# A change to a kernel

A Trainium2 kernel in Tile. Each change is traced through the code before it is run; then its result is given, and at the end why.

## The inputs

The reference program's inputs, by name, type and shape:

~~~text
x: float32 [2708, 128]
adj: float32 [2708, 2708]
L0_gnn_W: float32 [128, 128]
L0_gnn_b: float32 [128]
L1_gnn_W: float32 [128, 128]
L1_gnn_a: float32 [1, 256]
L2_gnn_weight: float32 [128, 128]
L2_gnn_bias: float32 [128]
L3_gnn_node_weight: float32 [256, 128]
L3_gnn_node_bias: float32 [128]
L3_gnn_edge_weight: float32 [128, 128]
L3_gnn_edge_bias: float32 [128]
~~~

## The kernel

This version passes the check below. Parts that the changes do not touch are left out, as marked.

~~~python
import itertools
import math
from contextlib import ExitStack, contextmanager, nullcontext
import concourse.bass as bass
import concourse.tile as tile
from concourse import mybir
from concourse.masks import make_identity
from concourse._compat import with_exitstack
F32 = mybir.dt.float32
F16 = mybir.dt.float16
BF16 = mybir.dt.bfloat16
F32R = mybir.dt.float32r
I32 = mybir.dt.int32
AF = mybir.ActivationFunctionType
ALU = mybir.AluOpType
AX = mybir.AxisListType
N = 2708
F = 128
P = 128
NT = (N + P - 1) // P
NP = NT * P
BW = 512
NB = (N + BW - 1) // BW
KH = NT // 2
HALF = N // 2
SAMPLES = (1, 2, 3)
NS = len(SAMPLES) * P
CAP = 126
FIRST = NS // P
GM = 26
SENTINEL = 1.0e29
EMPTY = -1.0e5
RC_MAX = 10.0
MAXNORM = 1.0 - 0.004
MIN_NORM = 1e-15
MIN_NORM2 = 1e-30
LN_EPS = 1e-5
ATANH_MAX = 0.5 * math.log((1.0 + MAXNORM) / (1.0 - MAXNORM))
def rows(t):
    return min(P, N - t * P)
def width(b):
    return min(BW, N - b * BW)
def tiles(b):
    return range(b * (BW // P), min(NT, (b + 1) * (BW // P)))
# ... lines 45 to 62 left out
):
    nc = tc.nc
    const = ctx.enter_context(tc.tile_pool(name="const", bufs=1))
    col = ctx.enter_context(tc.tile_pool(name="col", bufs=1))
    psum = ctx.enter_context(tc.tile_pool(name="psum", bufs=1, space=bass.MemoryType.PSUM))
    ident = const.tile([P, P], F32, tag="ident", name="ident")
    make_identity(nc, ident)
    ones = const.tile([P, P], F32, tag="ones", name="ones")
    nc.gpsimd.memset(ones, 1.0)
    mean_w = const.tile([P, P], F32, tag="mean_w", name="mean_w")
    nc.gpsimd.memset(mean_w, 1.0 / F)
    centre_w = const.tile([P, P], F32, tag="centre_w", name="centre_w")
    nc.gpsimd.tensor_sub(centre_w, ident, mean_w)
    eps_c = const.tile([P, 1], F32, tag="eps", name="eps_c")
    nc.gpsimd.memset(eps_c, LN_EPS)
    one_c = const.tile([P, 1], F32, tag="one", name="one_c")
    nc.gpsimd.memset(one_c, 1.0)
    ones_b = const.tile([P, P], BF16, tag="ones_b", name="ones_b")
    nc.gpsimd.memset(ones_b, 1.0)
    upper = const.tile([P, P], BF16, tag="upper", name="upper")
# ... lines 83 to 86 left out
    iota_i = const.tile([P, P], I32, tag="iota_i", name="iota_i")
    def iota(name, n, base, step, channel, dt=F32):
        nc.gpsimd.iota(iota_i[:, :n], pattern=[[step, n]], base=base, channel_multiplier=channel)
        t = const.tile([P, n], dt, tag=name, name=name)
        nc.gpsimd.tensor_copy(t, iota_i[:, :n])
        return t
# ... lines 93 to 97 left out
    valid = const.tile([P, NT], F32, tag="valid", name="valid")
    nc.gpsimd.tensor_scalar(valid, node_z, 0.0, None, op0=ALU.is_lt)
    pad_big = const.tile([P, NT], F32, tag="pad_big", name="pad_big")
    nc.gpsimd.tensor_scalar(pad_big, node_z, 0.0, None, op0=ALU.is_ge)
    nc.gpsimd.tensor_scalar(pad_big, pad_big, 1.0e30, None, op0=ALU.mult)
    sel = const.tile([P, 4], BF16, tag="sel", name="sel")
    nc.gpsimd.memset(sel, 0.0)
    behind = const.tile([P, 2], F32, tag="behind", name="behind")
# ... lines 106 to 110 left out
    neg_sum = const.tile([P, NB * NB], F32, tag="neg_sum", name="neg_sum")
    nc.gpsimd.memset(neg_sum, 0.0)
    row_sum = const.tile([P, NT], F32, tag="row_sum", name="row_sum")
    x = const.tile([P, NP], F32, tag="x", name="x")
    nc.gpsimd.memset(x[:, N:], 0.0)
    def load_const(src, shape, name):
        t = const.tile(shape, F32, tag=name, name=name)
        nc.scalar.dma_start(out=t, in_=src)
        return t
# ... lines 120 to 122 left out
    w1ext = const.tile([P, F + 2], F32, tag="w1ext", name="w1ext")
# ... lines 124 to 126 left out
    w2T_s, b2_s, b3n_s, b3e_s = (const.tile([P, F], F32, tag=n, name=n) for n in ("w2T_s", "b2_s", "b3n_s", "b3e_s"))
    w3_s = const.tile([P, 3 * F], F32, tag="w3_s", name="w3_s")
    def load_later():
        nc.scalar.dma_start(out=w2T_s, in_=w2T)
        nc.scalar.dma_start(out=b2_s, in_=b2.partition_broadcast(P))
        nc.scalar.dma_start(out=w3_s[:, :F], in_=w3e)
        nc.scalar.dma_start(out=w3_s[:, F : 2 * F], in_=w3n[:F, :])
        nc.scalar.dma_start(out=w3_s[:, 2 * F :], in_=w3n[F:, :])
        nc.scalar.dma_start(out=b3n_s, in_=b3n.partition_broadcast(P))
        nc.scalar.dma_start(out=b3e_s, in_=b3e.partition_broadcast(P))
    def centre(w, n, name):
        m = const.tile([P, n], F32, tag=name, name=name)
        nc.vector.tensor_reduce(m, w, AX.X, ALU.add)
        nc.vector.tensor_scalar(m, m, 1.0 / F, None, op0=ALU.mult)
        nc.vector.tensor_tensor(w, w, m.unsqueeze(2).to_broadcast([P, n, F]), op=ALU.subtract)
    centre(w0T_s.unsqueeze(1), 1, "w0_m")
    def acc_tile(b, name):
        return psum.tile([P, BW], F32, tag=f"acc{b}", name=name)
    def ps_tile(name):
        return psum.tile([P, BW], F32, tag="ps", name=name, bufs=2)
    pools = {}
    PE, ACT, DVE = mybir.EngineType.PE, mybir.EngineType.Activation, mybir.EngineType.DVE
    latest = {}
    @contextmanager
    def queued(*engines):
        traced = nc.cur_bb.bb.instructions
        n = len(traced)
        with ExitStack() as st:
            for e in engines:
                if e in latest:
                    st.enter_context(tc.issue_after(latest[e]))
            yield
        for i in traced[n:]:
            if i.engine in engines:
                latest[i.engine] = i
    def big_tile(tag, name, node_major=True, bufs=1):
        shape = [P, NT, F] if node_major else [P, NP]
        return pools["big"].tile(shape, F32, tag=tag, name=name, bufs=bufs)
    def bslice(b):
        return slice(b * BW, b * BW + width(b))
    def stream_pool():
        return tc.tile_pool(name="stream", bufs=3)
    def a_row(pool, k):
        t = pool.tile([P, N], F32, tag="as", name=f"as{k}")
        nc.sync.dma_start(out=t[: rows(k), :], in_=adjT[k * P : k * P + rows(k), :])
        return t
    def column_sums(dst, sq, b, w_col):
        for t in tiles(b):
            o = t * P - b * BW
            nc.tensor.matmul(dst[:, t : t + 1], lhsT=sq[:, o : o + P], rhs=w_col, start=True, stop=True)
    def square_block(src, b, name):
        sq = pools["blk"].tile([P, BW], F32, tag="sq", name=name)
        w = width(b)
        if w % P:
            nc.gpsimd.memset(sq[:, w : len(tiles(b)) * P], 0.0)
        nc.scalar.activation(sq[:, :w], src, AF.Square)
        return sq
    def bcast_block(src, b, name):
        ps = ps_tile(name)
        for t in tiles(b):
            o = t * P - b * BW
            nc.tensor.transpose(ps[:, o : o + P], src[:, t : t + 1].to_broadcast([P, P]), ident)
        return ps
    def spread(ps, src, b):
        for i, t in enumerate(tiles(b)):
            nc.tensor.transpose(ps[:, i * P : (i + 1) * P], src[:, i : i + 1].to_broadcast([P, P]), ident)
        return ps
    def group_sums(st, at, sq, b, w_cols):
        for i in range(len(tiles(b))):
            nc.tensor.matmul(
                st[32 * i : 32 * i + 32, at : at + P],
                lhsT=w_cols[:, :32],
                rhs=sq[:, i * P : (i + 1) * P],
                start=True,
                stop=True,
            )
    def three_terms(two, r, rest, term, begun=False):
        n = r.shape[0]
        for i, dst in enumerate((rest, two)):
            src = rest if i else r
            if i or not begun:
                nc.vector.tensor_copy(term, src)
            nc.vector.scalar_tensor_tensor(dst, term, behind[:n, i : i + 1], src, op0=ALU.mult, op1=ALU.add)
    def group_spread(ps, two, b):
        n = 32 * len(tiles(b))
        for i in range(len(tiles(b))):
            nc.tensor.matmul(
                ps[:, i * P : (i + 1) * P],
                lhsT=sel[:n, i : i + 1].to_broadcast([n, P]),
                rhs=two,
                start=True,
                stop=True,
            )
        return ps
    def norm_wide(pv, s, b, out, sq, r):
        w = width(b)
        nc.scalar.activation(sq[:, :w], s, AF.Square)
        nc.tensor.matmul(pv[:, :w], lhsT=mean_w, rhs=sq[:, :w], start=True, stop=True)
        nc.scalar.activation(r[:, :w], pv[:, :w], AF.Sqrt, bias=eps_c)
        nc.vector.reciprocal(r[:, :w], r[:, :w])
        nc.vector.tensor_mul(out, s, r[:, :w])
# ... lines 228 to 241 left out
    def layernorm(s, emit=None):
# ... lines 243 to 250 left out
        rstd = col.tile([P, NT], F32, tag="rstd", name="rstd")
# ... lines 252 to 260 left out
    def c_tile(name, n=NT):
        return col.tile([P, n], F32, tag=name, name=name)
    def clipped_norm(name, src, n=NT):
        t = c_tile(name, n)
        nc.vector.tensor_scalar(t, src, MIN_NORM2, None, op0=ALU.max)
        nc.scalar.activation(t, t, AF.Sqrt)
        return t
    def proj_scale(name, norm, n=NT):
        t = c_tile(name, n)
        nc.vector.tensor_scalar(t, norm, MAXNORM, None, op0=ALU.max)
        nc.vector.reciprocal(t, t)
        nc.vector.tensor_scalar(t, t, MAXNORM, None, op0=ALU.mult)
        return t
# ... lines 274 to 293 left out
    def divided(name, a, b, n=NT):
        t = c_tile(name, n)
        nc.vector.reciprocal(t, b)
        nc.vector.tensor_mul(t, a, t)
        return t
    def multiplied(name, a, b, n=NT):
        t = c_tile(name, n)
        nc.vector.tensor_mul(t, a, b)
        return t
    y = const.tile([P, F], F32, tag="y", name="y")
    y2 = c_tile("y2", 1)
    bsum = const.tile([P, F], F32, tag="bsum", name="bsum")
    w2ext = const.tile([P, F + 1], F32, tag="w2ext", name="w2ext")
    curved = []
    def prepare_rest():
        ysq = const.tile([P, F], F32, tag="ysq", name="ysq")
# ... lines 310 to 324 left out
    def dense_attention(u_sb, xw_d, rc, w_row, w_col):
        with tc.tile_pool(name="l1", bufs=2) as lp, tc.tile_pool(name="slices", bufs=NT) as slp:
# ... lines 327 to 331 left out
            def leaky_exp(t):
                nc.vector.scalar_tensor_tensor(t, t, 0.01, t, op0=ALU.mult, op1=ALU.max)
                nc.scalar.activation(t, t, AF.Exp)
            def prepare(i):
                b, j = steps[i]
                w, jw = width(b), rows(j)
                if j == 0:
# ... lines 339 to 342 left out
                    rb[b] = lp.tile([P, BW], F32, tag="rb", name=f"rb{b}")
# ... lines 344 to 348 left out
                d = lp.tile([P, NT, P], F32, tag="den", name=f"den{i}")
# ... lines 350 to 353 left out
                dt = lp.tile([P, BW], F32, tag="den_t", name=f"den_t{i}")
# ... lines 355 to 357 left out
            def numerator(i):
# ... lines 359 to 362 left out
                for k in range(NT):
                    kw = rows(k)
                    if j == 0:
                        slices[k] = slp.tile([P, BW], F32, tag="sl", name=f"sl{b}_{k}")
# ... lines 367 to 370 left out
                att = lp.tile([P, BW], F32, tag="att", name=f"att{i}")
                inv = lp.tile([P, BW], F32, tag="inv", name=f"inv{i}")
# ... lines 373 to 380 left out
            def aggregate(i, att):
# ... lines 382 to 388 left out
                if j == NT - 1:
                    ut = lp.tile([P, BW], F32, tag="ut", name=f"ut{b}", bufs=1)
# ... lines 391 to 406 left out
    def general_rest(u_sb):
        with stream_pool() as sp, tc.tile_pool(name="l3", bufs=1) as l3:
# ... lines 409 to 432 left out
            def evict_mx(t0, m, ps):
                nc.vector.tensor_copy(mx[:, t0 : t0 + m, :], ps)
                nc.scalar.activation(tmp[:, t0 : t0 + m, :], ps, AF.Square)
# ... lines 436 to 520 left out
            nd = [l3.tile([P, NT, 3, F], BF16, tag=f"nd{n}", name=f"nd{n}") for n in range(n_mask)]
            def evict_p(t0, m, ps):
                nc.vector.tensor_copy(edge[:, t0 : t0 + m, :], ps[:, :, :F])
                for n in range(n_mask):
                    rest = pools["blk"].tile([P, F], F32, tag="rest", name=f"rest{t0}_{n}", bufs=3)
                    for u in range(m):
                        part = ps[:, u, (n + 1) * F : (n + 2) * F]
                        dst = nd[n][:, t0 + u]
                        nc.scalar.copy(dst[:, 0, :], part)
                        nc.vector.tensor_sub(rest, part, dst[:, 0, :])
                        nc.scalar.copy(dst[:, 1, :], rest)
                        nc.vector.tensor_sub(dst[:, 2, :], rest, dst[:, 1, :])
            node_major_products(w3_s, 3 * F, evict_p)
            acc = [acc_tile(b, f"a3_{b}") for b in range(NB)]
            for k in range(NT):
# ... lines 536 to 538 left out
                for n in range(n_mask):
                    m = l3.tile([P, N], BF16, tag=f"mask{n}", name=f"mask{n}_{k}", bufs=1)
                    op = ALU.is_lt if n else ALU.is_gt
                    nc.vector.tensor_scalar(m[:kw, :], at[:kw, :], 0.0, None, op0=op)
                    masks.append(m)
                dg = pools["blk"].tile([P, P], F32, tag="dg", name=f"dg{k}")
# ... lines 545 to 575 left out
    e1_l, e2_l, gj_l, occ_l = (col.tile([P, GM], F32, tag=n, name=n) for n in ("e1_l", "e2_l", "gj_l", "occ_l"))
    inval = col.tile([P, GM], F32, tag="inval", name="inval")
    row_i = col.tile([P, 2, GM], I32, tag="row_i", name="row_i")
    xw_i = col.tile([P, GM], I32, tag="xw_i", name="xw_i")
    flag_i = col.tile([1, 1], I32, tag="flag_i", name="flag_i")
    v = col.tile([P, GM + 1], F32, tag="v", name="v")
    sc = col.tile([P, GM], F32, tag="sc", name="sc")
    bi = col.tile([P, GM], F32, tag="bi", name="bi")
    def group_matrix(dst, g):
        pg = ps_tile(f"gb{g}")
        nc.tensor.transpose(pg[:, :P], gj_l[:, g : g + 1].to_broadcast([P, P]), ident)
        nc.scalar.activation(dst[:, g, 2:], pg[:, 2:P], AF.Relu, scale=sc[:, g : g + 1], bias=bi[:, g : g + 1])
    rc = col.tile([P, NT, 2], F32, tag="rc", name="rc")
    rcl = col.tile([P, 2, NT], F32, tag="rcl", name="rcl")
    cmp_v = col.tile([P, 2, NT], F32, tag="cmp_v", name="cmp_v")
    samples = col.tile([P, NS], F32, tag="samples", name="samples")
    w_first = samples.rearrange("p (g j) -> p g j", j=P)
    counts = col.tile([P, 2, NS], BF16, tag="counts", name="counts")
    nc.gpsimd.memset(counts, 0.0)
    counted = col.tile([P, 2, NT + 1], F32, tag="counted", name="counted")
    nc.gpsimd.memset(counted[:, :, 0:1], 0.0)
    xw = const.tile([P, NT, F], F32, tag="xw", name="xw")
# ... lines 598 to 602 left out
    def prepare_finish():
        pw = ps_tile("pw")
        nc.tensor.matmul(pw[:, :2], lhsT=w1T_s, rhs=a1_s, start=True, stop=True)
        nc.vector.tensor_copy(w1ext[:, F : F + 2], pw[:, :2])
        centre(w1ext[:, :F].unsqueeze(1), 1, "w1_m")
        pb0 = ps_tile("pb0")
        nc.tensor.matmul(pb0[:, :1], lhsT=centre_w, rhs=b0_s, start=True, stop=True)
        nc.vector.tensor_copy(b0_s, pb0[:, :1])
    late = ctx.enter_context(tc.tile_pool(name="late", bufs=1))
    q_b = late.tile([P, NP], F32, tag="q_b", name="q_b")
    ut = late.tile([P, NP], F32, tag="ut", name="ut")
    ctx_keep = ctx.enter_context(ExitStack())
    keep = ctx_keep.enter_context(tc.tile_pool(name="keep", bufs=1))
    keep.tile([P, 2, BW], F32, tag="last", name="last_0", bufs=NB - 1)
# ... lines 617 to 620 left out
        (3, 3): 1, (4, 3): 5,
        (4, 4): 2,
    }
    free_places = [6, 9, 3, 7, 10, 1, 11]
    kept = {}
    fetches = iter([(d, c) for d in range(NB - 2) for c in range(NB)])
    waiting, held = [], {}
    def fetch_next():
        while True:
            if not waiting:
                waiting.extend(itertools.islice(fetches, 1))
            if not waiting:
                return
            d, c = waiting[0]
            if c == NB - 1:
                t = thin_place((0, 1, 2, 0)[d], f"B{d}_{c}")
            elif free_places:
                held.setdefault(d, []).append(free_places.pop(0))
                t = big_place(held[d][-1], f"B{d}_{c}")
            else:
                return
            waiting.pop()
            kept[d, c] = fill_tile(t, d, c)
    e1 = c_tile("e1")
    e2 = c_tile("e2")
    q4 = (N - 4 * BW) // 4
    order = [0, NB - 2, NB - 1, *range(1, NB - 2)]
    steps = iter([(d, i) for d in order for i in range(len(tiles(d)))])
    sums_of = [(c, 0, BW, 32 * c, 0, 0) for c in range(4)]
    sums_of += [(4, i * q4, min(BW, (i + 1) * q4), 32 * i, 1, 0) for i in range(4)]
    sums_of += [(5, 0, width(5), 96, 1, BW - 3 * q4)]
    tot = []
    def whole_sum(n):
        if not tot:
            tot.extend(acc_tile(i, f"t1_{i}") for i in range(2))
        for d, i in itertools.islice(steps, n):
            k = tiles(d)[i]
            kw = rows(k)
            for c, a, b, o, bank, at in sums_of:
                last = nc.tensor.matmul(
                    tot[bank][o : o + 1, at : at + b - a],
                    lhsT=e1[:kw, k : k + 1],
                    rhs=kept[d, c][:kw, i, a:b],
                    start=(k == 0 and at == 0),
                    stop=(d == order[-1] and i == 3),
                    skip_group_check=True,
                )
            if i == len(tiles(d)) - 1:
                if d == NB - 2:
                    free_places.extend([4, 8, 0, 5, 2])
                elif d < NB - 2:
                    free_places.extend(held.pop(d))
                fetch_next()
        return last
    def fill_tile(t, d, c):
        w = width(c)
        k0 = d * BW
        full = width(d) // P
        nc.sync.dma_start(
            out=t[:, :full, :w],
            in_=adjT[k0 : k0 + full * P, bslice(c)].rearrange("(t p) c -> p t c", p=P),
        )
        if full < len(tiles(d)):
            nc.gpsimd.memset(t[:, full, :w], 0.0)
            nc.sync.dma_start(out=t[: N - k0 - full * P, full, :w], in_=adjT[k0 + full * P :, bslice(c)])
        return t
    def big_place(i, name):
        if i == 11:
            return ut[:, : 4 * BW].rearrange("p (t c) -> p t c", c=BW)
        return keep.tile([P, 4, BW], F32, tag=f"place{i}", name=name)
    def thin_place(i, name, nt=4):
        return keep.tile([P, nt, width(NB - 1)], F32, tag=f"thin{i}", name=name)
    with tc.tile_pool(name="tri", bufs=1) as tp:
        z = q_b.rearrange("p (t f) -> p t f", f=F)
        node_major_products(w0T_s, F, lambda t0, m, ps: nc.scalar.copy(z[:, t0 : t0 + m, :], ps))
        dcol = c_tile("dcol")
        nc.gpsimd.memset(row_sum, 0.0)
        acc = [acc_tile(b, f"a0_{b}") for b in range(NB)]
        begun = set()
        def load_tile(d, c):
            name = f"A{d}_{c}"
            if c == NB - 1 and d not in (2, 3):
                t = thin_place(min(d, d % 2 + 2), name, len(tiles(d)))
            elif d < c:
                t = tp.tile([P, 4, BW], F32, tag="up", name=name, bufs=3)
            elif d < NB - 1:
                t = big_place(places[d, c], name)
            else:
                t = keep.tile([P, 2, BW], F32, tag="last", name=name, bufs=NB - 1)
            return fill_tile(t, d, c)
# ... lines 711 to 750 left out
        def unit(c):
            for i, t in enumerate(tiles(c)):
                kw = rows(t)
                if c < NB - 2:
                    own = kept[c, c][:kw, i, i * P : i * P + kw]
                    nc.gpsimd.tensor_add(own, own, ident[:kw, :kw])
                else:
                    nc.tensor.matmul(
                        acc[c][:, i * P : i * P + kw],
# ... lines 760 to 765 left out
        def row_products(c):
            for e in range(c + 1):
                multiply(c, e, kept[c, e])
        def centred(blocks):
            for b in blocks:
                w, cs = width(b), bslice(b)
                xc = ps_tile(f"xc{b}")
                nc.tensor.matmul(xc[:, :w], lhsT=centre_w, rhs=x[:, cs], start=True, stop=True)
                nc.scalar.copy(x[:, cs], xc[:, :w])
        works = {}
        def node_span(c):
            return slice(tiles(c)[0], tiles(c)[-1] + 1)
        def last_products(c, part):
            with queued(PE):
                if part == 0 and c >= NB - 2:
                    unit(c)
                todo = [(d, k) for d in range(NB - 2, NB) if d >= c for k in tiles(d)]
                for d, k in todo[2 * part : 2 * part + 2]:
                    multiply(d, c, kept[d, c], [k])
        def degree_rows(c):
            w = width(c)
            works[c] = tp.tile([P, 4, BW], F32, tag="up", name=f"work{c}", bufs=3)
            with queued(PE):
                pd = spread(ps_tile(f"db{c}"), dcol[:, node_span(c)], c)
            with queued(ACT):
                nc.scalar.copy(works[c][:, 0, :w], pd[:, :w])
        def summed_up(c):
            w, cs = width(c), bslice(c)
            dw, s, sq = (works[c][:, i, :w] for i in range(3))
            with queued(DVE):
                nc.vector.tensor_mul(s, acc[c][:, :w], dw)
                nc.vector.scalar_tensor_tensor(s, s, b0_s, x[:, cs], op0=ALU.add, op1=ALU.add)
            with queued(ACT):
                nc.scalar.activation(sq, s, AF.Square)
        def norm_roots(c):
            w, n = width(c), 32 * len(tiles(c))
            sq, own = works[c][:, 2], works[c][:n, 3]
            pv = acc_tile(c, f"var0_{c}")
            if w % P:
                nc.gpsimd.memset(sq[:, w : len(tiles(c)) * P], 0.0)
            with queued(PE):
                group_sums(pv, 0, sq, c, mean_w)
            r, rest = own[:, :P], own[:, P : 2 * P]
            term, two = (own[:, i * P : (i + 1) * P].bitcast(BF16)[:, :P] for i in (2, 3))
            with queued(ACT):
                nc.scalar.activation(r, pv[:n, :P], AF.Ln, bias=eps_c[:n, :])
                nc.scalar.activation(term, r, AF.Exp, scale=-0.5)
                nc.scalar.activation(r, r, AF.Exp, scale=-0.5)
            with queued(DVE):
                three_terms(two, r, rest, term, True)
            works[c, "r"] = two
        def normed(c):
            w, cs = width(c), bslice(c)
            pr = acc_tile(c, f"rs0_{c}")
            with queued(PE):
                group_spread(pr, works[c, "r"], c)
            with queued(DVE):
                nc.vector.tensor_mul(x[:, cs], works[c][:, 1, :w], pr[:, :w])
        def projected(c):
            ts, span = tiles(c), node_span(c)
            for h, t0 in enumerate(range(ts[0], ts[-1] + 1, 2)):
                px = ps_tile(f"xw{t0}") if h else acc_tile(c, f"xw{t0}")
                with queued(PE):
                    for i in range(2):
                        nc.tensor.matmul(
                            px[:, i * (F + 2) : (i + 1) * (F + 2)],
                            lhsT=x[:, (t0 + i) * P : (t0 + i + 1) * P],
                            rhs=w1ext,
                            start=True,
                            stop=True,
                        )
                pv = px[:, : 2 * (F + 2)].rearrange("p (t f) -> p t f", f=F + 2)
                with queued(ACT):
                    nc.scalar.copy(rc[:, t0 : t0 + 2, :], pv[:, :, F:])
                    nc.scalar.copy(xw[:, t0 : t0 + 2, :], pv[:, :, :F])
            nc.sync.dma_start(
                out=xw_d[ts[0] * P : (ts[-1] + 1) * P, :].rearrange("(t p) f -> p t f", p=P), in_=xw[:, span, :]
            )
        def clamped(c):
            span = node_span(c)
            with queued(DVE):
                nc.vector.tensor_scalar(
                    rcl[:, :, span].rearrange("p i t -> p t i"),
                    rc[:, span, ::-1],
                    RC_MAX,
                    -RC_MAX,
                    op0=ALU.min,
                    op1=ALU.max,
                )
                nc.vector.tensor_copy(cmp_v[:, 0, span], rcl[:, 0, span])
                nc.vector.tensor_scalar(cmp_v[:, 1, span], rcl[:, 1, span], -1.0, None, op0=ALU.mult)
                if c == NB - 1:
                    for i in range(2):
                        nc.vector.tensor_add(cmp_v[:, i, span], cmp_v[:, i, span], pad_big[:, span])
            with queued(ACT):
                nc.scalar.activation(e1[:, span], rcl[:, 0, span], AF.Exp)
            if c == 0:
                ps = ps_tile("samples_ps")
                with queued(PE):
                    for q, t in enumerate(SAMPLES):
                        nc.tensor.transpose(
                            ps[:, q * P : (q + 1) * P], rcl[:, 0, t : t + 1].to_broadcast([P, P]), ident
                        )
                with queued(DVE):
                    nc.vector.tensor_copy(samples, ps[:, :NS])
                    nc.vector.memset(samples[:, 0:1], -SENTINEL)
                    nc.vector.memset(samples[:, 1:2], SENTINEL)
        def count(c, a=0, b=8):
            with queued(DVE):
                for t, i in itertools.islice(itertools.product(tiles(c), range(2)), a, b):
                    nc.vector.scalar_tensor_tensor(
                        counts[:, i, :],
                        samples,
                        cmp_v[:, i, t : t + 1],
                        counts[:, i, :],
                        op0=ALU.is_gt,
                        op1=ALU.add,
                        accum_out=counted[:, i, t + 1 : t + 2],
                    )
        def sum_rows(n):
            with queued(PE):
                return whole_sum(n)
        scaled = None
        below = xw.rearrange("p t f -> p (t f)")[:, : 4 * BW].rearrange("p (t c) -> p t c", c=BW)
        checks = {}
        def check(d, c, t):
            nt, w = len(tiles(d)), width(c)
            with tc.issue_after(rooted[0]) if rooted else nullcontext():
                checks[d, c] = nc.scalar.activation(
                    below[:, :nt, :w],
                    t[:, :nt, :w],
                    AF.Relu,
                    scale=-1.0,
                    accum_out=neg_sum[:, NB * c + d : NB * c + d + 1],
                ).ins
        rooted = []
        for c in range(NB):
            w = width(c)
            part = ut[:, : 4 * BW].rearrange("p (t c) -> p t c", c=BW)
            at = {}
            for d in range(NB):
                at[d] = load_tile(d, c)
                nt = len(tiles(d))
                if d < NB - 2:
                    check(d, c, at[d])
                    if (d, c) == (1, 0):
                        with tc.issue_after(checks[d, c]):
                            load_later()
                if d == 1:
                    with tc.issue_after(scaled) if scaled is not None else nullcontext():
                        nc.vector.tensor_add(part[:, :, :w], at[0][:, :, :w], at[1][:, :, :w])
                elif d > 1:
# ... lines 918 to 930 left out
                row_products(c - 1)
            if c == 2:
                prepare_finish()
        with tc.issue_after(scaled), tc.issue_after(rooted[0]):
            prepare_rest()
        with tc.issue_after(curved[0]):
            latest[ACT] = nc.scalar.preload_act_table_set("natural_log_exp_and_others").ins
        nc.sync.dma_start(out=diag_d, in_=bass.AP(tensor=adjT.tensor, offset=0, ap=[[N + 1, N], [1, 1]]))
        fetch_next()
        degree_rows(0)
        degree_rows(1)
        for c in range(NB - 1):
            for part in range(3):
                last_products(c, part)
                if c and part == 0:
                    norm_roots(c - 1)
                    if c > 1:
                        count(c - 2, 4, 7)
                elif c and part == 1:
                    normed(c - 1)
                    if c > 1:
                        count(c - 2, 7)
            if c:
                projected(c - 1)
                degree_rows(c + 1)
            summed_up(c)
            if c:
                clamped(c - 1)
                count(c - 1, 0, 4 if c < NB - 2 else 1)
        last_products(NB - 1, 0)
        summed_up(NB - 1)
        count(NB - 3, 1, 3)
        norm_roots(NB - 2)
        norm_roots(NB - 1)
        sum_rows(1)
        count(NB - 3, 3, 6)
        normed(NB - 2)
        sum_rows(1)
        normed(NB - 1)
        count(NB - 3, 6)
        projected(NB - 2)
        projected(NB - 1)
        sum_rows(2)
        clamped(NB - 2)
        count(NB - 2)
        clamped(NB - 1)
        count(NB - 1)
    carry0 = xw.rearrange("p t f -> p (t f)")[0:2, :]
    nc.gpsimd.memset(carry0, 0.0)
    with ctx_keep:
        with queued(ACT):
            nc.scalar.activation(e2, rcl[:, 0, :], AF.Exp, scale=0.01)
        with tc.tile_pool(name="sort", bufs=1) as st_p:
            def srt(shape, name, dt=F32, bufs=1, tag=None):
                return st_p.tile(shape, dt, tag=tag or name, name=name, bufs=bufs)
            lim = srt([P, 2, len(SAMPLES)], "lim")
            prev = srt([P, 2, len(SAMPLES)], "prev")
            below_s = [acc_tile(4 + i, f"below{i}") for i in range(2)]
            with queued(PE):
                nc.tensor.matmul(below_s[0][:, :NS], lhsT=ones_b, rhs=counts[:, 0, :], start=True, stop=True)
            for i in range(2):
                if i:
                    nc.tensor.matmul(below_s[i][:, :NS], lhsT=ones_b, rhs=counts[:, i, :], start=True, stop=True)
                for q in range(len(SAMPLES)):
                    nc.tensor.matmul(
                        below_s[i][:, NS + q : NS + q + 1],
                        lhsT=counts[:, i, q * P : (q + 1) * P],
                        rhs=ones_b[:, 0:1],
                        start=True,
                        stop=True,
                    )
            for i in range(2):
                nc.vector.tensor_scalar(
                    lim[:, i, :], below_s[i][:, NS : NS + len(SAMPLES)], float(-CAP), None, op0=ALU.add
                )
                for q in range(len(SAMPLES)):
                    junk = srt([P, NS], f"jp{i}_{q}", F16, 2, "jk")
                    nc.vector.tensor_scalar(
                        junk,
                        below_s[i][:, :NS],
                        lim[:, i, q : q + 1],
                        None,
                        op0=ALU.is_lt,
                        op1=ALU.add,
                        accum_out=prev[:, i, q : q + 1],
                    )
            nc.vector.tensor_tensor(prev[:, 0, :], prev[:, 0, :], prev[:, 1, :], op=ALU.max)
            prev_ps = ps_tile("prev_ps")
            sum_rows(2)
            with queued(PE):
                for q in range(len(SAMPLES)):
                    nc.tensor.transpose(
                        prev_ps[:, q * P : (q + 1) * P], prev[:, 0, q : q + 1].to_broadcast([P, P]), ident
                    )
            for b in range(NB):
                w, cs = width(b), bslice(b)
                sum_rows(3 if b < 2 else 1)
                with queued(PE):
                    pr = bcast_block(rcl[:, 0, :], b, f"rb{b}")
                with queued(ACT):
                    nc.scalar.activation(q_b[:, cs], pr[:, :w], AF.Exp, scale=0.99)
            prev_row = srt([P, NS], "prev_row", F16)
            nc.vector.tensor_copy(prev_row, prev_ps[:, :NS])
            nc.vector.memset(v[:, 0:1], 1.0)
            for g in range(GM):
                junk = srt([P, NS], f"jk{g}", F16, 2, "jk")
                nc.vector.tensor_scalar(
                    junk,
                    prev_row,
                    v[:, g : g + 1],
                    None,
                    op0=ALU.is_lt,
                    op1=ALU.add,
                    accum_out=v[:, g + 1 : g + 2],
                )
            terms = srt([P, 3, 2, NT], "terms", BF16)
            rest = srt([P, 2, NT], "rest")
            nc.gpsimd.tensor_copy(terms[:, 0], rcl)
            nc.gpsimd.tensor_sub(rest, rcl, terms[:, 0])
            nc.gpsimd.tensor_copy(terms[:, 1], rest)
            nc.gpsimd.tensor_sub(terms[:, 2], rest, terms[:, 1])
            upto = srt([P, 2, NT], "upto")
            nc.vector.tensor_sub(upto, counted[:, :, :NT], counted[:, :, 1:])
# ... lines 1054 to 1087 left out
                            skip_group_check=True,
                        )
                        for t in range(tb - 1):
                            first = max(t + 1, ta)
                            nc.tensor.matmul(
                                low[i, h][:, (first - ta) * GM : nn],
                                lhsT=ones_b,
                                rhs=oh[i][:, t, :].unsqueeze(1).to_broadcast([P, tb - first, GM]),
                                start=False,
                                stop=(t == tb - 2),
                                skip_group_check=True,
                            )
            lists = []
            for i in range(2):
                for n in range(3):
                    nc.vector.tensor_mul(
                        val[i][:, :, 2 + n, :], oh[i], terms[:, n, i, :].unsqueeze(2).to_broadcast(grid)
                    )
                for h, (ta, tb) in enumerate(((0, t_a), (t_a, NT))):
                    nn = (tb - ta) * GM
                    nc.vector.tensor_mul(
                        pos[i][:, ta:tb, :], low[i, h][:, :nn].rearrange("p (t g) -> p t g", g=GM), oh[i][:, ta:tb, :]
                    )
                nc.vector.tensor_reduce(slot[:, i, :], pos[i], AX.X, ALU.add)
                nc.vector.tensor_scalar(slot[:, i, :], slot[:, i, :], 2.0, None, op0=ALU.add)
                ps = ps_tile(f"list{i}")
                sum_rows(2)
                for t in range(NT):
                    if i == 0 and t in (8, 16):
                        sum_rows(1)
                    ohs = srt([P, P], f"ohs{i}_{t}", BF16, 10, "ohs")
                    nc.vector.tensor_scalar(ohs, iota_b, slot[:, i, t : t + 1], None, op0=ALU.is_equal)
                    with queued(PE):
                        nc.tensor.matmul(
                            ps[:, : 6 * GM],
                            lhsT=ohs,
                            rhs=val[i][:, t, :, :].rearrange("p n g -> p (n g)"),
                            start=(t == 0),
                            stop=(t == NT - 1),
                        )
                lists.append(ps[:, : 6 * GM].rearrange("p (n g) -> p n g", g=GM))
                li = srt([P, 6, GM], f"list_s{i}")
                nc.vector.tensor_copy(li, lists[i])
                node, value, occ = li[:, 0, :], li[:, 2, :], li[:, 5, :]
                nc.vector.scalar_tensor_tensor(node, node, float(P), li[:, 1, :], op0=ALU.mult, op1=ALU.add)
                if i == 0:
                    for h in range(2):
                        fi = srt([P, GM], f"fi{h}", F32, 2, "fi")
                        nc.vector.tensor_scalar(fi, node, 2.0, float(h), op0=ALU.mult, op1=ALU.add)
                        nc.vector.tensor_scalar(row_i[:, h, :], fi, 0.0, float(2 * N - 1), op0=ALU.max, op1=ALU.min)
                else:
                    nc.vector.tensor_scalar(inval, occ, -1.0, 1.0, op0=ALU.mult, op1=ALU.add)
                    nc.vector.scalar_tensor_tensor(node, inval, float(N), node, op0=ALU.mult, op1=ALU.add)
# ... lines 1141 to 1146 left out
                if i == 0:
                    nc.scalar.activation(e1_l, value, AF.Exp)
                    nc.scalar.activation(e2_l, value, AF.Exp, scale=0.01)
                else:
                    nc.scalar.activation(gj_l, value, AF.Exp, scale=0.99)
                    nc.vector.tensor_copy(occ_l, occ)
# ... lines 1153 to 1163 left out
    def fit_nodes():
        nc.gpsimd.tensor_scalar(good, row_sum, 1e-10, None, op0=ALU.is_ge)
        for val, lo, hi in ((row_sum, 0.0, 1e10), (rc[:, :, 0], -RC_MAX, RC_MAX), (rc[:, :, 1], -RC_MAX, RC_MAX)):
            for bound, op in ((lo, ALU.is_ge), (hi, ALU.is_le)):
                nc.gpsimd.tensor_scalar(fits, val, bound, None, op0=op)
                nc.gpsimd.tensor_mul(good, good, fits)
        nc.gpsimd.tensor_mul(good, good, valid)
    gs = c_tile("gs", 1)
    def added_up():
        below0, okb = (c_tile(n, 1) for n in ("below0", "okb"))
        nc.vector.tensor_reduce(below0, neg_sum, AX.X, ALU.add)
        nc.vector.tensor_scalar(below0, below0, 0.0, None, op0=ALU.is_le)
        nc.vector.tensor_scalar(okb, v[:, GM : GM + 1], float(NS), None, op0=ALU.is_equal)
        nc.vector.tensor_mul(okb, okb, below0)
        nc.vector.tensor_scalar(good, good, okb, None, op0=ALU.mult)
        nc.vector.tensor_reduce(gs, good, AX.X, ALU.add)
    def checked():
        gps = ps_tile("gps")
        nc.tensor.matmul(gps[0:1, 0:1], lhsT=gs, rhs=ones[:, 0:1], start=True, stop=True)
        nc.vector.tensor_scalar(flag_i, gps[0:1, 0:1], float(N), None, op0=ALU.not_equal)
    def grouped_attention(u_sb, rows_g):
        adj_h = adjT.rearrange("k (h w) -> (k h) w", h=2)
        chunks = [(0, BW), (BW, 2 * BW), (2 * BW, HALF)]
        with tc.tile_pool(name="main", bufs=1) as mp:
            w_all = mp.tile([P, GM, P], F32, tag="w_all", name="w_all")
            xw_g = mp.tile([P, GM, F], F32, tag="xw_g", name="xw_g")
            gat, att, ln_n, uacc = {}, {}, {}, {}
            num_tags = [("acc3", 1), ("acc4", 1), ("acc5", 1), ("ps", 2), ("ps", 2)]
            def gather(q):
                h, g = divmod(q, GM)
                gat[q] = rows_g[:, q % 4 * HALF : (q % 4 + 1) * HALF]
                got = nc.gpsimd.indirect_dma_start(
                    out=gat[q],
                    out_offset=None,
                    in_=adj_h,
                    in_offset=bass.IndirectOffsetOnAxis(ap=row_i[:, h, g : g + 1], axis=0),
                )
                return got.ins
            def group_xw(g, behind):
                with tc.issue_after(behind):
                    nc.gpsimd.indirect_dma_start(
                        out=xw_g[:, g, :],
                        out_offset=None,
                        in_=xw_d,
                        in_offset=bass.IndirectOffsetOnAxis(ap=xw_i[:, g : g + 1], axis=0),
                    )
            def node_major_u(t, on_act):
                pu = ps_tile(f"pu{t}")
                kw = rows(t)
                nc.tensor.transpose(pu[:, :P], ut[:, t * P : (t + 1) * P], ident)
                dst, src, by = u_sb[:kw, t, :], pu[:kw, :P], e2[:kw, t : t + 1]
                if on_act:
                    nc.scalar.activation(dst, src, AF.Copy, scale=by)
                else:
                    nc.vector.tensor_scalar(dst, src, by, None, op0=ALU.mult)
            def carry(q):
                h0 = q // GM * HALF
                with queued(DVE):
                    nc.vector.tensor_copy(gat[q][0:2, :], carry0[:, h0 : h0 + HALF])
            def numerators(q):
                h, g = divmod(q, GM)
                h0 = h * HALF
                ln_n[q] = mp.tile([P, HALF], F32, tag="ln_n", name=f"ln{q}", bufs=2)
                att[q] = mp.tile([P, HALF], F32, tag="att", name=f"att{q}", bufs=3)
                with queued(DVE):
                    nc.vector.tensor_scalar(
                        att[q], q_b[:, h0 : h0 + HALF], gj_l[:, g : g + 1], 1.0, op0=ALU.mult, op1=ALU.max
                    )
                w = (w_first if g < FIRST else w_all)[:, g, :]
                for c, (ca, cb) in enumerate(chunks):
                    tag, nb = num_tags[(3 * q + c) % 5]
                    num = psum.tile([P, BW], F32, tag=tag, name=f"num{q}_{c}", bufs=nb)
# ... lines 1236 to 1252 left out
            def weighted(q):
                with queued(DVE):
                    nc.vector.tensor_mul(att[q], att[q], ln_n[q])
            def aggregate(q):
# ... lines 1257 to 1268 left out
                if g == GM - 1:
                    for c, (ca, cb) in enumerate(chunks):
                        src, dst = uacc[h][c][:, : cb - ca], ut[:, h * HALF + ca : h * HALF + cb]
                        if c < 2:
                            with queued(ACT):
                                nc.scalar.copy(dst, src)
                        else:
                            with queued(DVE):
                                nc.vector.tensor_copy(dst, src)
# ... lines 1278 to 1322 left out
    def fast_rest(u_sb, pieces, scratch_pool, blk):
        rot = {"n": 0}
        def scratch(name):
            tag, nb = (("acc0", 1), ("ps", 2), ("acc1", 1), ("ps", 2), ("acc2", 1))[rot["n"] % 5]
            rot["n"] += 1
            return psum.tile([P, BW], F32, tag=tag, name=name, bufs=nb)
        def small(name, n):
            return scratch_pool.tile([P, n], F32, tag=name, name=name)
        def tile_span(b):
            return tiles(b)[0], tiles(b)[-1] + 1
        begun = {}
        def product(weights, b, name, upto=NT, fixed=False):
            w = width(b)
            if name not in begun:
                begun[name] = [psum.tile([P, BW], F32, tag=f"acc{3 + b % 3}", name=name), 0, None]
            acc, done, pc = begun[name]
            for k in range(done, upto):
# ... lines 1340 to 1342 left out
                kw = rows(k)
                with queued(PE) if fixed else nullcontext():
                    nc.tensor.matmul(
                        acc[:, :w],
# ... lines 1347 to 1353 left out
        def meanwhile(b, n):
            if b == NB - 1:
                product(h, 0, "a2_0", n, True)
                return queued(PE)
            return nullcontext()
        def feature_sums(sq, b, name, w_col):
            st = scratch(name)
            column_sums_at(st, sq, b, w_col)
            return st
        def column_sums_at(st, sq, b, w_col, at=0):
            for i, t in enumerate(tiles(b)):
                nc.tensor.matmul(
                    st[:, at + i : at + i + 1], lhsT=sq[:, i * P : (i + 1) * P], rhs=w_col, start=True, stop=True
                )
        def group_wide(name, r, b):
            n = 32 * len(tiles(b))
            two, term = (blk.tile([P, P], BF16, tag=t, name=f"{t}_{name}")[:n, :] for t in ("two", "term"))
            three_terms(two, r, blk.tile([P, P], F32, tag="rest3", name=f"rest3_{name}")[:n, :], term)
            return group_spread(scratch(name), two, b)
        def group_roots(name, st, b):
            n = 32 * len(tiles(b))
            r = blk.tile([P, P], F32, tag="gr", name=name)
            nc.scalar.activation(r[:n, :], st[:n, :P], AF.Sqrt, bias=eps_c[:n, :])
            nc.vector.reciprocal(r[:n, :], r[:n, :])
            return r[:n, :]
        def norm_groups(q, s, b, out):
            st = scratch(f"st_{q}{b}")
            group_sums(st, 0, square_block(s, b, f"sq_{q}{b}"), b, mean_w)
            pr = group_wide(f"pr_{q}{b}", group_roots(f"gr_{q}{b}", st, b), b)
            nc.vector.tensor_mul(out, s, pr[:, : width(b)])
# ... lines 1384 to 1401 left out
        sums = scratch_pool.tile([P, 3, NT], F32, tag="sums", name="sums")
        var, mx2, mxy = sums[:, 0, :], sums[:, 1, :], sums[:, 2, :]
        rstd = scratch_pool.tile([P, NT], F32, tag="rstd", name="rstd1")
        mx = q_b.rearrange("p (t f) -> p t f", f=F)
        h = mx
        def after_attention(b, acc):
# ... lines 1408 to 1410 left out
            s = blk.tile([P, BW], F32, tag="s", name=f"s1_{b}")
# ... lines 1412 to 1416 left out
            else:
                sg = scratch(f"sg{b}")
                group_sums(sg, 0, asq, b, mean_w)
                v4 = blk.tile([P, P], F32, tag="v4", name=f"v4_{b}")
# ... lines 1421 to 1445 left out
            for i, t in enumerate(tiles(b)):
                junk = blk.tile([P, F], F32, tag="junk", name=f"junk{t}")
                nc.scalar.activation(junk, mx[:, t, :], AF.Square, accum_out=mx2[:, t : t + 1])
        def hyperbolic(q, ta, tb):
            n = tb - ta
            def T(name):
                return small(f"{name}_{q}", n)
            def stt(o, i0, sc, i1, op0, op1):
                nc.vector.scalar_tensor_tensor(o, i0, sc, i1, op0=op0, op1=op1)
            v, m2, my, r = var[:, ta:tb], mx2[:, ta:tb], mxy[:, ta:tb], rstd[:, ta:tb]
            nr = scratch_pool.tile([P, 2, n], F32, tag=f"nr_{q}", name=f"nr_{q}")
# ... lines 1457 to 1462 left out
            inv = scratch_pool.tile([P, 2, n], F32, tag=f"inv_{q}", name=f"inv_{q}")
# ... lines 1464 to 1507 left out
            for i, t in enumerate(range(ta, tb)):
                yt = blk.tile([P, F], F32, tag="yt", name=f"yt{t}")
# ... lines 1510 to 1517 left out
        node = scratch_pool.tile([P, NT, 2, F], F32R, tag="node", name="node")
        def after_hyperbolic(b, acc):
# ... lines 1520 to 1522 left out
            s = blk.tile([P, BW], F32, tag="s", name=f"s2_{b}")
# ... lines 1524 to 1531 left out
            nr = blk.tile([P, 2 * P], F32, tag="unr", name=f"unr{b}", bufs=1)[: 32 * n]
            inv = blk.tile([P, 2 * P], F32, tag="uinv", name=f"uinv{b}", bufs=1)[: 32 * n]
            g = blk.tile([P, P], F32, tag="ug", name=f"ug{b}", bufs=1)[: 32 * n]
# ... lines 1535 to 1565 left out
        for b in range(NB):
            w, cs = width(b), bslice(b)
            acc = psum.tile([P, BW], F32, tag=f"acc{3 + b % 3}", name=f"a3_{b}")
            for i in range(2):
                pc = pieces(b, i, i == 1)
                for ma, mb in ((0, 6), (6, KH)):
                    mask = scratch_pool.tile([P, 6, BW], F32R, tag="mask", name=f"mask{b}_{i}_{ma}", bufs=2)
                    last = i == 1 and mb == KH
                    mf = mb - 1 if last else mb
                    nc.vector.tensor_scalar(
                        mask[:, : mf - ma, :w], pc[:, ma:mf, :w], 0.0, None, op0=ALU.is_gt
                    )
                    if last:
                        kw = rows(NT - 1)
                        nc.vector.tensor_scalar(
# ... lines 1581 to 1603 left out
            s = blk.tile([P, BW], F32, tag="s", name=f"s3_{b}")
            nc.vector.scalar_tensor_tensor(s[:, :w], x[:, cs], 2.0, acc[:, :w], op0=ALU.mult, op1=ALU.add)
            ob = blk.tile([P, BW], F32, tag="ob", name=f"ob{b}")
            if b == NB - 1:
                norm_wide(scratch(f"var3_{b}"), s[:, :w], b, ob[:, :w], blk.tile([P, BW], F32, tag="sq", name=f"wsq3_{b}"), blk.tile([P, BW], F32, tag="rs", name=f"rs3_{b}"))
            else:
                norm_groups("l3_", s[:, :w], b, ob[:, :w])
            nc.sync.dma_start(out=outT[:, cs], in_=ob[:, :w])
    with tc.tile_pool(name="cb_b", bufs=1) as cb_b, tc.tile_pool(name="cb_a", bufs=2) as cb_a:
        u_sb = xw
        rows_g = cb_b.tile([P, KH, BW], F32, tag="cb", name="rows_g").rearrange("p t c -> p (t c)")
        grouped_attention(u_sb, rows_g)
        with (
            tc.tile_pool(name="rest", bufs=1) as rest_p,
            tc.tile_pool(name="blk2", bufs=2) as blk2,
        ):
            pools["blk"] = blk2
            count = {"n": 0}
            def pieces(b, i, diagonal=False):
                n = count["n"]
                count["n"] += 1
                pool = cb_b if n % 3 == 2 else cb_a
                t = pool.tile([P, KH, BW], F32, tag="cb", name=f"cb{n}")
                w, cs = width(b), bslice(b)
# ... lines 1628 to 1645 left out
    with tc.If(marks["flag"] > 0):
        with tc.tile_pool(name="any", bufs=1) as any_p, tc.tile_pool(name="blk", bufs=2) as blk:
# ... lines 1648 to 1653 left out
def kernel(**inputs):
# ... lines 1655 to 1677 left out
    for name, v in laid.items():
        v = _np.ascontiguousarray(v)
        arrays[f"in_{name}_dram"] = v
        args.append(nc.dram_tensor(f"in_{name}_dram", v.shape, _mybir.dt.from_np(v.dtype), kind="ExternalInput").ap())
    args.append(nc.dram_tensor("out_0_dram", (F, N), _mybir.dt.float32, kind="ExternalOutput").ap())
# ... lines 1683 to 1687 left out
~~~

## The check

Each version is built for the chip and then run in the instruction-level simulator with its race detector on. The run must end, and the outputs must be finite and agree with the reference within bounds. A version can fail by a data race, a semaphore race, a deadlock, NaN or inf, wrong values, a read of memory that it has not written, or a refusal by the build. The simulator fills memory that was never written with NaN and refuses most reads of bytes that still belong to an earlier tile. Tile gives a tile its slot at its first write; tiles of one tag take their slots in the order in which the code first writes them, while other ready work may be reordered; a deadlock over slots is found when the kernel is built.

## Change 1, to the kernel above

~~~diff
--- before.py
+++ after.py
@@ -644,7 +644,7 @@
     e1 = c_tile("e1")
     e2 = c_tile("e2")
     q4 = (N - 4 * BW) // 4
-    order = [0, NB - 2, NB - 1, *range(1, NB - 2)]
+    order = [0, 1, NB - 2, NB - 1, *range(2, NB - 2)]
     steps = iter([(d, i) for d in order for i in range(len(tiles(d)))])
     sums_of = [(c, 0, BW, 32 * c, 0, 0) for c in range(4)]
     sums_of += [(4, i * q4, min(BW, (i + 1) * q4), 32 * i, 1, 0) for i in range(4)]
@@ -657,7 +657,7 @@
             k = tiles(d)[i]
             kw = rows(k)
             for c, a, b, o, bank, at in sums_of:
-                last = nc.tensor.matmul(
+                nc.tensor.matmul(
                     tot[bank][o : o + 1, at : at + b - a],
                     lhsT=e1[:kw, k : k + 1],
                     rhs=kept[d, c][:kw, i, a:b],
@@ -671,7 +671,6 @@
                 elif d < NB - 2:
                     free_places.extend(held.pop(d))
                 fetch_next()
-        return last
     def fill_tile(t, d, c):
         w = width(c)
         k0 = d * BW
@@ -884,7 +883,7 @@
                     )
         def sum_rows(n):
             with queued(PE):
-                return whole_sum(n)
+                whole_sum(n)
         scaled = None
         below = xw.rearrange("p t f -> p (t f)")[:, : 4 * BW].rearrange("p (t c) -> p t c", c=BW)
         checks = {}
@@ -954,6 +953,8 @@
                 projected(c - 1)
                 degree_rows(c + 1)
             summed_up(c)
+            if c in (NB - 3, NB - 2):
+                sum_rows(2)
             if c:
                 clamped(c - 1)
                 count(c - 1, 0, 4 if c < NB - 2 else 1)
@@ -962,7 +963,7 @@
         count(NB - 3, 1, 3)
         norm_roots(NB - 2)
         norm_roots(NB - 1)
-        sum_rows(1)
+        sum_rows(2)
         count(NB - 3, 3, 6)
         normed(NB - 2)
         sum_rows(1)
@@ -970,7 +971,7 @@
         count(NB - 3, 6)
         projected(NB - 2)
         projected(NB - 1)
-        sum_rows(2)
+        sum_rows(1)
         clamped(NB - 2)
         count(NB - 2)
         clamped(NB - 1)
@@ -1016,7 +1017,7 @@
                     )
             nc.vector.tensor_tensor(prev[:, 0, :], prev[:, 0, :], prev[:, 1, :], op=ALU.max)
             prev_ps = ps_tile("prev_ps")
-            sum_rows(2)
+            sum_rows(1)
             with queued(PE):
                 for q in range(len(SAMPLES)):
                     nc.tensor.transpose(
@@ -1024,7 +1025,7 @@
                     )
             for b in range(NB):
                 w, cs = width(b), bslice(b)
-                sum_rows(3 if b < 2 else 1)
+                sum_rows(2 if b < 4 else 0)
                 with queued(PE):
                     pr = bcast_block(rcl[:, 0, :], b, f"rb{b}")
                 with queued(ACT):
@@ -1111,7 +1112,7 @@
                 nc.vector.tensor_reduce(slot[:, i, :], pos[i], AX.X, ALU.add)
                 nc.vector.tensor_scalar(slot[:, i, :], slot[:, i, :], 2.0, None, op0=ALU.add)
                 ps = ps_tile(f"list{i}")
-                sum_rows(2)
+                sum_rows(3 if i == 0 else 0)
                 for t in range(NT):
                     if i == 0 and t in (8, 16):
                         sum_rows(1)
~~~

### Trace

1. The diff, hunk by hunk.
 - `order` goes from [0, 4, 5, 1, 2, 3] to [0, 1, 4, 5, 2, 3] (NB = 6). This moves which `kept[d, c]` are summed when, and so when `fetch_next` refills the `place*` and `thin*` tags.
 - `last = nc.tensor.matmul(` loses its name, `return last` goes, and `sum_rows` returns nothing.
 - A new `sum_rows(2)` at c = 3 and c = 4 moves the first write of `tot` (tags acc0, acc1).
 - Call sizes change: 1→2 after `norm_roots`, 2→1 after `projected`, 2→1 at `prev_ps`, 3/1→2/0 in the bcast loop, 2→3/0 at `list{i}`.

2. Does the sum still cover all 22 tiles? Old: 1+1+2+2+(3+3+1+1+1+1)+2+1+1+2 = 22. New: 2+2+2+1+1 = 8, then 1 makes 9, 2·4 makes 17, 3 at i = 0 makes 20, t = 8 and t = 16 make 22, and i = 1 adds 0. The totals agree. The old 22 also rules out a further summing call in the unseen lines, since an exhausted `steps` would have left `last` unbound.

3. Zero-size calls: with n = 0 the old `return last` would have met an unbound name at b = 4. The return is gone, and `queued(PE)` with no instructions leaves `latest` alone. No printed caller uses the returned value.

4. Start and stop flags. `start=(k == 0 and at == 0)` fires at tile 0, which is still first. `stop=(d == order[-1] and i == 3)` needs order[-1] = 3, which holds, and tile 15 is still the last step.
 In bank 1, q4 = 165. Row 96 holds columns 0..17 from the chunk with start, then 17..165 from block 5 without it. The Trainium skill states that a first matmul clears the bits of the bank and quadrant, so block 5's first write finds clear bits and overwrites; its columns are disjoint. Bank 0 has one chunk per quadrant.

5. Is acc0 or acc1 still wanted when `tot` claims it at c = 3? acc0 last serves `rs0_0` and `xw0`, from `normed(0)` and `projected(0)` at c = 1. acc1 serves `rs0_1` and `xw4` at c = 2. At c = 3 `norm_roots(2)`, `normed(2)` and `projected(2)` use acc2, and later calls use acc3 to acc5 and `ps`. `prepare_rest` is partly unseen but is traced before this loop. In the sort, `below_s` uses acc4 and acc5. The tags of `low` are unseen, but `tot` already existed there before. Nothing printed claims acc0 or acc1 between the new and old starting points.

6. Are the `e1` columns written before use? At c = 3 tiles 0, 1 and at c = 4 tiles 2, 3 are read; `clamped(0)` at c = 1 writes 0..3. Tiles 4..7 come from `clamped(1)` at c = 2. Tiles 16..21 are first summed in the sort, after `clamped(4)` and `clamped(5)`. Tiles 8..15 have `clamped(2)` and `clamped(3)` at c = 3 and 4. No column is read unwritten.

7. Fetches by hand.
 - Initial: (0,0..4) take 6, 9, 3, 7, 10; (0,5) takes thin0; (1,0) takes 1; (1,1) takes 11; (1,2) waits.
 - End of d = 0, at c = 4: (1,2)→6, (1,3)→9, (1,4)→3, (1,5)→thin1, (2,0)→7, (2,1)→10; (2,2) waits.
 - End of d = 1, in the call after `projected`: freed [1, 11, 6, 9, 3]; (2,2)→1, (2,3)→11, (2,4)→6, (2,5)→thin2, (3,0)→9, (3,1)→3; (3,2) waits.
 - End of d = 4: [4, 8, 0, 5, 2]; (3,2)→4, (3,3)→8, (3,4)→0, (3,5)→thin0.
 `held.pop(1)`, `held.pop(2)` and `held.pop(3)` all find entries. Every block is fetched before its sum is traced.

8. Place 11 is `ut`, rewritten for (2,3) after all four steps of d = 1 have read (1,1). It is one tile, so the write waits for those reads by tracked dependency. `part` used it earlier.

9. thin2 is the suspicious tag. In `load_tile`, A4_5 has `thin_place(min(4, 2))`, which is thin2, and `kept[4, 5]` is summed with d = 4. Under the old order (2,5) was fetched only once d = 4 had ended. Now B2_5 is traced before those reads, with one buffer. Is A4_5 overwritten early, or does a cycle form?
 The release of a tile depends on all its accessors, so the DMA of B2_5 waits for the d = 4 matmuls, tiles 16..19, traced later. Overwriting early is thereby excluded.

10. For a cycle, those matmuls would have to need B2_5. PE's chain puts d = 4 after d = 1 and before d = 2. Only d = 2 reads B2_5, at tile 8 onward, after tile 19. Between the fetch and tile 19 PE also runs the `below_s` products, the `prev` transposes and the first bcast blocks. These need `counts`, `prev` and `rcl`, from DVE, ACT and earlier PE work, none of it loaded through the sync queue.
 Even if later sync DMAs stood behind B2_5, those would be (3,0) and (3,1), wanted only by d = 3. The xw_d stores of `projected(4)` and `projected(5)` are traced before it. No edge returns from B2_5 to tile 16..19, so this is a late load and not a deadlock on the printed lines.

11. The other old tiles: `kept[4, 0..4]` sit in places released after d = 4, and `kept[5, c]` in the `last` buffers and thin3, which no fetch takes. thin1's earlier A1_5 belongs to the first pass. thin0 for (3,5) follows B0_5's sums.

12. Do the early sums at c = 3 wait on something later on PE? They need B0_*, whose DMAs are traced before `degree_rows(0)` and go into places of blocks with d < 4, while the remaining `last_products` read only d = 4 and 5. `row_products` for those blocks is earlier. PE may stall, but not on its own successors.

13. End of life: the last sum is at i = 0, t = 16, inside `with ctx_keep`, before `keep` closes. The reader of `tot` lies in unseen lines; the sum finishes no later than before, since i = 1 now adds nothing.

14. Weighing: counts, flags, banks and `e1` all close. The riskiest access is B2_5 into thin2 while A4_5 still has readers to come; the release on all accessors and the PE order of d = 4 before d = 2 close it. A slot deadlock in the build is the remaining risk. The forecast is a pass.

Verdict before the run: it passes the check (chance of passing: 71 in 100).

### Result

The version passed the check. It also gave the right result on a Trainium2 chip.

## Why change 1 passed

A near version read memory that it had not written, or went out of bounds:

~~~text
RuntimeError: Attempt to read data for sbuf tensor e1_182 (id: 61) accessed memory that's uninitialized
~~~

From that version to this one:

~~~diff
--- before.py
+++ after.py
@@ -972,5 +972,5 @@
         projected(NB - 2)
         projected(NB - 1)
-        sum_rows(2)
+        sum_rows(1)
         clamped(NB - 2)
         count(NB - 2)
@@ -1113,5 +1113,5 @@
                 nc.vector.tensor_scalar(slot[:, i, :], slot[:, i, :], 2.0, None, op0=ALU.add)
                 ps = ps_tile(f"list{i}")
-                sum_rows(2 if i == 0 else 0)
+                sum_rows(3 if i == 0 else 0)
                 for t in range(NT):
                     if i == 0 and t in (8, 16):
~~~

The tightest place is the ninth summed tile. With `order` = [0, 1, 4, 5, 2, 3], eight steps use tiles 0 to 7, and the ninth reads `lhsT=e1[:kw, k : k + 1]` at k = 16. The printed line that writes that column is the Exp in `clamped(4)`: `nc.scalar.activation(e1[:, span], rcl[:, 0, span], AF.Exp)`.

Before `clamped(NB - 2)` this version traces 2 + 2 + 2 + 1 + 1 = 8 steps, so it stops at tile 7, whose column `clamped(1)` wrote at c = 2. Tile 16 comes with the `sum_rows(1)` after `prev_ps`, when `clamped(4)` has been traced and Tile can order the read behind the write.

The near version had `sum_rows(2)` after `projected(NB - 1)`, hence nine steps. Tile 16 was then read ahead of its writer in the code, and no dependency on a later write can hold back an earlier read. The message names `e1_182` as uninitialized; that column 16 is meant is likely, since the message gives no column. The near version's `sum_rows(2 if i == 0 else 0)` kept its total at 22; here 3 does.

The rule is from the code (dependencies follow traced order), and the message confirms the unwritten read.

The trace in hindsight. Step 6 decided it: tiles 16..21 are "first summed in the sort, after `clamped(4)` and `clamped(5)`", exactly what the near version broke, though the step does not remark that one more step in the earlier call would break it. The trace named the `thin2` reuse as riskiest instead; the pass settles that doubt, and no slot deadlock arose.

Step 10 is false in "the first bcast blocks": tiles 17 and 18 precede block 0 and tile 19 precedes block 1, so only block 0 lies before tile 19. Its conclusion stands.

Step 2 goes too far where the old 22 "rules out" a further summing call in the unseen lines: a left-out call of one step before the old version's last `sum_rows(2)`, at `list1`, would have left that call one step, and `last` would still have been bound. The printed calls do add up to 22.

Step 5 leaves the tags of `low` unseen. Steps 9, 11 and 12 rest partly on left-out lines that fill `kept` and `places`; step 13 on the unseen reader of `tot`.

To carry over. When a change reorders a running sum or moves its calls earlier, count the steps traced before each call and check that every index it takes has its operand column written earlier in the code.
